# A change to a kernel

A Trainium2 kernel in raw Bass. Each change is traced through the code before it is run; then its result is given, and at the end why.

## The inputs

The reference program's inputs, by name, type and shape:

~~~text
x: float32 [8, 100, 256]
ctx_512: float32 [8, 361, 128]
L0_attn_Wk: float32 [256, 256]
L0_attn_bk: float32 [256]
L0_attn_Wv: float32 [256, 1024]
L0_attn_bv: float32 [1024]
L0_attn_Wf: float32 [1024, 256]
L0_attn_bf: float32 [256]
L0_xattn_Wq: float32 [256, 256]
L0_xattn_bq: float32 [256]
L0_xattn_Wk: float32 [128, 256]
L0_xattn_bk: float32 [256]
L0_xattn_Wv: float32 [128, 256]
L0_xattn_bv: float32 [256]
L0_ffn_W_shared: float32 [256, 256]
L0_ffn_b_shared: float32 [256]
L0_ffn_W_experts: float32 [8, 256, 256]
L0_ffn_b_experts: float32 [8, 256]
L0_ffn_W_router: float32 [8, 256]
L0_ffn_b_router: float32 [8]
L1_attn_w_qkv: float32 [768, 256]
L1_attn_w_proj: float32 [256, 256]
L1_attn_b_proj: float32 [256]
L1_xattn_Wq: float32 [256, 256]
L1_xattn_bq: float32 [256]
L1_xattn_Wk: float32 [128, 256]
L1_xattn_bk: float32 [256]
L1_xattn_Wv: float32 [128, 256]
L1_xattn_bv: float32 [256]
L1_xattn_Wo: float32 [256, 256]
L1_xattn_bo: float32 [256]
L1_ffn_centroids: float32 [8, 256]
L1_ffn_routing_bias: float32 [8]
L1_ffn_Wfc_r: float32 [8, 1024, 256]
L1_ffn_Wproj_r: float32 [8, 256, 1024]
L1_ffn_Wfc_sh: float32 [2, 1024, 256]
L1_ffn_Wproj_sh: float32 [2, 256, 1024]
L2_attn_w_qkv: float32 [256, 768]
L2_attn_b_qkv: float32 [768]
L2_attn_w_proj: float32 [256, 256]
L2_attn_b_proj: float32 [256]
L2_xattn_Wq: float32 [256, 1024]
L2_xattn_Wk: float32 [128, 1024]
L2_xattn_Wv: float32 [128, 1024]
L2_xattn_Wo: float32 [1024, 256]
L2_xattn_bo: float32 [256]
L2_ffn_w1_w: float32 [1024, 256]
L2_ffn_w1_s: float32 [1024]
L2_ffn_w2_w: float32 [1024, 256]
L2_ffn_w2_s: float32 [1024]
L2_ffn_h1_w: float32 [1024, 1024]
L2_ffn_h1_s: float32 [1024]
L2_ffn_h2_w: float32 [1024, 1024]
L2_ffn_h2_s: float32 [1024]
L2_ffn_w3_w: float32 [256, 1024]
L2_ffn_w3_s: float32 [256]
L3_attn_Wq: float32 [256, 256]
L3_attn_Wk: float32 [256, 64]
L3_attn_Wv: float32 [256, 64]
L3_attn_Wo: float32 [256, 256]
L3_xattn_Wq: float32 [256, 256]
L3_xattn_Wkv: float32 [512, 128]
L3_xattn_Wo: float32 [256, 256]
L3_ffn_gru_w_ih: float32 [3072, 256]
L3_ffn_gru_w_hh: float32 [3072, 1024]
L3_ffn_expr_w: float32 [1024, 256]
L3_ffn_ctx_w: float32 [1024, 256]
L3_ffn_ctx_b: float32 [1024]
L3_ffn_gate_w: float32 [8, 512, 256]
L3_ffn_up_w: float32 [8, 512, 256]
L3_ffn_down_w: float32 [8, 256, 512]
L3_ffn_shared_gate_w: float32 [512, 256]
L3_ffn_shared_up_w: float32 [512, 256]
L3_ffn_shared_down_w: float32 [256, 512]
~~~

## The kernel

This version passes the check below. Parts that the changes do not touch are left out, as marked.

~~~python
from contextlib import ExitStack, contextmanager
import numpy as np
import concourse.bass as bass
from concourse import mybir
F32 = mybir.dt.float32
I32 = mybir.dt.int32
ACT = mybir.ActivationFunctionType
ALU = mybir.AluOpType
AX = mybir.AxisListType.X
B, S, D, E = 8, 100, 256, 8
T = B * S
P = 128
C = D // P
NK, KR, KC = 361, 121, 3
NKP = KR * KC
CTX = 128
H = 16
HD = D // H
# ... lines 19 to 22 left out
HALF = T // 2
# ... lines 24 to 38 left out
WA, WA_N = packing(
# ... lines 40 to 45 left out
WB, WB_N = packing(
# ... lines 47 to 49 left out
WC, WC_N = packing(
# ... lines 51 to 55 left out
AT_WORK = 21500
# ... lines 57 to 65 left out
KINDS = dict(A=("first", "whole", "mixture", "turned", "cross"), B=("causal", "wide"), C=("band", "cross"))
# ... lines 67 to 72 left out
WB_USED = WB["r_bv"][0]
SMALL_LOADS = 10
PAIR_TILES = (T * 2 + E * (P - 1)) // P
TWO_HALVES = [(0, 0), (1, 0), (0, 1), (1, 1)] + [(f, half) for f in range(2, 8) for half in range(2)]
class Count:
    def __init__(self, eng, sems):
        self.eng, self.sems = eng, sems
        self.before, self.now = dict(d_evac=2, a_evac=2), {}
        self.lap, self.per, self.parity = None, {}, {"d": 0, "a": 0}
    def add(self, key, n=1):
        self.now[key] = self.now.get(key, 0) + n
        return self.now[key]
    def got(self, key):
        return self.now.get(key, 0)
    def value(self, key, n):
        value = self.before.get(key, 0) + n
# ... lines 89 to 92 left out
    def wait(self, key, n):
        self.eng.wait_ge(self.sems[key], self.value(key, n))
# ... lines 95 to 109 left out
def build(nc, dram, out):
    with ExitStack() as ctx:
        def sb(name, shape):
            return ctx.enter_context(nc.sbuf_tensor(name, shape, F32))
# ... lines 114 to 117 left out
        XNT = sb("XNT", [P, C, T])
        const = sb("const_sb", [P, CONST_N])
        arena = sb("arena", [P, ARENA])
# ... lines 121 to 124 left out
        small = sb("small", [S, 16, B, E])
        cent = sb("cent", [P, C * E])
# ... lines 127 to 130 left out
        rbias = sb("rbias", [S, E])
        banks = ctx.enter_context(nc.psum_tensor("banks", [P, 8, 512], F32))
        turned = scratch("turned", (B, D * S))
# ... lines 134 to 152 left out
        h0T = arena[:, AT_WORK:AT_WORK + 6400].rearrange("p (f t) -> p f t", f=8)
# ... lines 154 to 164 left out
        def block_of(at_, *dims):
            n_ = int(np.prod(dims))
            names_ = "abc"[:len(dims)]
            a = arena[:, at_:at_ + n_]
            return a if len(dims) == 1 else a.rearrange("p (%s) -> p %s" % (" ".join(names_), " ".join(names_)), **dict(zip(names_[:-1], dims)))
# ... lines 170 to 172 left out
        up_w = [block_of(a_, 2, 1024) for a_ in up_at[0]]
# ... lines 174 to 176 left out
        down_w = [block_of(a_, 8, D) for a_ in down_at[0]]
# ... lines 178 to 272 left out
        def room(n, start=None):
            nonlocal at
            if start is not None:
                at = start
            a = arena[:, at:at + n]
            at += n
            return a
# ... lines 280 to 289 left out
        mem = dict(A=common(WA_USED))
        here = mem["A"]
        here["ctx"] = room(B * NKP).rearrange("p (b k) -> p b k", b=B)
        here["vX"] = room(2 * KC * 512).rearrange("p (u c n) -> p u c n", u=2, c=KC)
        shared_at = at
        here["kS"] = room(4 * T).rearrange("p (c t) -> p c t", c=4)
        here["vA"] = room(2 * 1024).rearrange("p (u n) -> p u n", u=2)
# ... lines 297 to 303 stand in the diff
        gT = room(2 * S).rearrange("p (g s) -> p g s", g=2)
        f_b4 = room(D)
# ... lines 306 to 316 stand in the diff
        here["ctx"] = room(B * NKP, WB_USED).rearrange("p (b k) -> p b k", b=B)
        vbv = room(D)
        xbo_row = room(D)[0:1]
# ... lines 320 to 359 left out
        sem = {name: ctx.enter_context(nc.semaphore(name)) for name in names}
        block = ctx.enter_context(nc.Block())
        RING = {"d": 4, "a": 6}
        MARK = {}
# ... lines 364 to 370 left out
        def before(table, ph, i, own=0):
# ... lines 372 to 382 left out
        def columns_of(b, n=1):
            return slice(b * S, (b + n) * S)
# ... lines 385 to 388 left out
        def out_lag(kind):
            return 0 if kind == "mixture" else 2 if kind in ("turned", "first") else 1
        def unit_of(key):
            e, k = UNIT[key]
            return banks[:, 6 + e, :], "m_full%d" % e, "m_evac%d" % e, k
        def stored(i):
            return 16 * (i // 2 + 1)
        def drain_units(i, r):
# ... lines 397 to 402 stand in the diff
        def strip(j):
            return slice(32 * j, 32 * j + 32)
# ... lines 405 to 413 left out
        def _(pe):
            n = Count(pe, sem)
            def open_unit(ring):
                n.wait(ring + "_evac", n.got(ring + "_evac") - 1)
                bank = RING[ring] + n.parity[ring]
                n.parity[ring] ^= 1
                return banks[:, bank, :], n.add(ring + "_evac")
            def evacuated(ring, unit=None):
                n.wait(ring + "_evac", n.got(ring + "_evac") if unit is None else unit)
            def full(ring, last):
                last.then_inc(sem[ring + "_full"], 1)
                n.add(ring + "_full")
# ... lines 426 to 431 left out
            def tokens(ring, parts, cols, bias=None):
                u, k = open_unit(ring)
                for i, (a, b) in enumerate(parts):
                    last = nc.tensor.matmul(u[0:S, 0:cols], a, b, start=i == 0, stop=bias is None and i == len(parts) - 1)
                if bias is not None:
                    last = nc.tensor.matmul(u[0:S, 0:cols], ones[0:1, 0:S], bias, start=False, stop=True)
                full(ring, last)
                return k
            passed = {}
            def wait(name, value):
                if passed.get(name, 0) < value:
                    pe.wait_ge(sem[name], value)
                    passed[name] = value
            opened, ring, held = [0, 0], [1], []
            def open_m(*key):
                assert key not in UNIT, key
                e = 1 - held[0] if held else 1 - ring[0]
                ring[0] = e
                if opened[e]:
                    wait("m_evac%d" % e, opened[e])
                opened[e] += 1
                UNIT[key] = e, opened[e]
                return banks[:, 6 + e, :], "m_full%d" % e
            def need(*key):
                _, _, evac, value = unit_of(key)
                wait(evac, value)
# ... lines 458 to 471 left out
            def group_work(ph, i, r):
# ... lines 473 to 528 left out
                if (i, r) == next_at(ph):
                    turn_group(ph, len(KINDS[ph]), 0)
            def drain_unit(m):
                i, q = m // 6, m % 6
                u, full_ = open_m("C", "xw", i, q)
# ... lines 534 to 539 stand in the diff
                nc.tensor.matmul(u[:, 0:NK], w[:, c * P:(c + 1) * P], mem[ph]["ctx"][:, i % B, 0:NK], start=True, stop=True
                                 ).then_inc(sem[full_], 1)
            def values_of(ph, i, half):
                if kind_of(ph, i) == "whole":
                    w, keys = wa("x_wv").rearrange("p (h e) -> p h e", h=H), [slice(*e) for e in EXACT]
                else:
                    w = (wa("y_wv") if ph == "A" else wc("x_wv")).rearrange("p (h e) -> p h e", h=H)[:, :, 0:HD]
# ... lines 547 to 649 left out
                            last = nc.tensor.matmul(banks[0:S, 4 + jj, columns_of(c)], k_, q_, start=True, stop=True, skip_group_check=True)
                last.then_inc(sem["t_full"], 1)
# ... lines 652 to 657 stand in the diff
                for k in range(4):
                    for e in range(2):
# ... lines 660 to 663 left out
                u, full_ = open_m(ph, "sum", i, half)
# ... lines 665 to 709 left out
            def out_product(ph, i):
# ... lines 711 to 724 left out
                elif kind == "first":
                    wait("gelu", 2 * b + 2)
# ... lines 727 to 790 left out
                    nc.tensor.matmul(w[0:EXACT[c][1] - EXACT[c][0], :], mem[ph]["ctx"][:, j % B, slice(*EXACT[c])],
                                     wb("x_wv")[:, 512 * half:512 * half + 512], start=True, stop=True).then_inc(sem[full_], 1)
# ... lines 793 to 811 left out
            def stream(ph):
                for i in range(-3, items_of(ph) + 2):
                    if i == (-1 if ph == "C" else -3):
                        wait("set_done", 1 + "ABC".index(ph))
                    now, then = kind_of(ph, i), kind_of(ph, i + 1)
                    past, later = kind_of(ph, i - 1), kind_of(ph, i + 2)
                    if ph == "A" and later == "whole":
                        wait("l_wa", 32)
                        wait("l_ctxs", 16)
# ... lines 821 to 825 left out
                    for r in range(4):
# ... lines 827 to 845 left out
                        if units[:1] == [0]:
                            wait("l_gru", 16)
                            need(ph, "xT", len(KINDS[ph]), 0, 1)
                        if now == "cross":
# ... lines 850 to 855 stand in the diff
                            keys_of(ph, i + 2, r - 1)
                        if now == "cross":
# ... lines 858 to 892 left out
            def turn_rest(ph):
                wait("ln", norms_before(ph, len(KINDS[ph]), 1) + 1)
# ... lines 895 to 897 left out
            def all_features(ring, parts, half):
                u, k = open_unit(ring)
                for i, (w, x) in enumerate(parts):
                    last = nc.tensor.matmul(u[:, 0:HALF], w, x[:, half * HALF:(half + 1) * HALF],
                                            start=i == 0, stop=i == len(parts) - 1)
                full(ring, last)
                return k
# ... lines 905 to 917 stand in the diff
                return n.value("a_full", k)
            def sort_pairs(stage):
                pe.wait_ge(sem["picked"], stage + 1)
                u, _ = open_unit("d")
# ... lines 922 to 928 left out
            def turn_pairs(stage, t):
# ... lines 930 to 933 left out
                if t >= 2:
                    pe.wait_ge(sem["xt_evac"], stage * PAIR_TILES + t - 1)
# ... lines 936 to 939 left out
            def pairs_ready(stage, t):
                pe.wait_ge(sem["xt_evac"], stage * PAIR_TILES + t + 1)
# ... lines 942 to 954 left out
            def pairs_down(t, k):
                evacuated("a", k)
                pe.wait_ge(sem["l_down%d" % (t % 3)], load_of(0, t))
                u, k = open_unit("d")
                for f in range(8):
                    last = nc.tensor.matmul(u[:, 0:D], pair_h[:, t % 2, f, :], down_w[t % 3][:, f, :], start=f == 0, stop=f == 7)
                full("d", last)
# ... lines 962 to 978 stand in the diff
            RING["a"] = 2
            for t in range(PAIR_TILES + 1):
                if t + 1 < PAIR_TILES:
                    turn_pairs(0, t + 1)
                if t < PAIR_TILES:
# ... lines 984 to 987 left out
            pe.wait_ge(sem["l_up%d" % shared_slot], load_of(0, PAIR_TILES))
            features(up_w[shared_slot], range(16))
            evacuated("a")
            pe.wait_ge(sem["l_down%d" % shared_slot], load_of(0, PAIR_TILES))
            down(h0T, down_w[shared_slot], 8)
            pe.wait_ge(sem["l_wb"], 16 * 4)
            stream("B")
            pe.wait_ge(sem["l_w2"], 32)
            for q, (f, half) in enumerate(TWO_HALVES):
                if q == 2:
                    turn_rest("B")
                all_features("a", [(w1[:, kk, f * P:(f + 1) * P], XNT[:, kk, :]) for kk in range(C)], half)
                all_features("d", [(w2[:, kk, f * P:(f + 1) * P], XNT[:, kk, :]) for kk in range(C)], half)
            evacuated("d")
            MARK["slots"] = []
# ... lines 1003 to 1014 left out
            pe.wait_ge(sem["l_ctxs"], 48)
# ... lines 1016 to 1018 left out
            def token_products(i, w, units):
                rows = min(P, T - i * P)
                for q in range(units):
                    ring = "ad"[q % 2]
# ... lines 1023 to 1060 left out
            def step_of(i, turned):
                pe.wait_ge(sem["h_turned"], turned + 1)
                gates(i, 0, (0, 1, 2, 3), opens=True)
                gates(i, 1, (0, 1), opens=True)
                pe.wait_ge(sem["h_turned"], turned + 2)
# ... lines 1066 to 1131 left out
        def _(act):
# ... lines 1133 to 1139 left out
            def evac(dst, rows, cols, func=ACT.Copy, scale=1.0):
                nc.scalar.activation(dst, like(dst, take()[0:rows, 0:cols]), func, scale=scale).then_inc(sem["a_evac"], 1)
            def taken(*key):
                u, full_, evac_, value = unit_of(key)
                act.wait_ge(sem[full_], value)
                return u, evac_
            def evacuate(dst, rows, cols, *key, func=ACT.Copy, bias=0.0, scale=1.0):
                u, evac_ = taken(*key)
                nc.scalar.activation(dst, u[0:rows, 0:cols], func, bias=bias, scale=scale).then_inc(sem[evac_], 1)
            def group_work(ph, i, r):
                qA = mem[ph].get("qA")
                for s, kind in enumerate(KINDS[ph]):
                    for g in range(2):
# ... lines 1153 to 1157 left out
                        if kind == "band" and (at_, r) == (0, 3):
                            u, evac_ = taken(ph, s, g, "v")
# ... lines 1160 to 1199 left out
                if (i, r) == next_at(ph):
                    for kk in range(C):
                        u, evac_ = taken(ph, "xT", len(KINDS[ph]), 0, kk)
# ... lines 1203 to 1214 left out
            def values_of(ph, i, half):
                lo, hi, rows = ((0, 2, 120), (2, 3, KR))[half]
                u, evac_ = taken(ph, "vX", i, half)
# ... lines 1218 to 1268 left out
            def stream(ph):
                nc.scalar.preload_act_table(ACT.Exp)
                for i in range(-3, items_of(ph) + 2):
                    if i == (-1 if ph == "C" else -3):
                        act.wait_ge(sem["set_done"], 1 + "ABC".index(ph))
                    now, then = kind_of(ph, i), kind_of(ph, i + 1)
# ... lines 1275 to 1279 left out
                    for r in range(4):
# ... lines 1281 to 1292 left out
                        if now == "cross":
                            exponentials(ph, i, 2 * r + 1)
# ... lines 1295 to 1300 stand in the diff
                            nc.scalar.activation(XNT[:, :, columns_of(b)], u[:, 0:2 * S].rearrange("p (c q) -> p c q", c=C), ACT.Copy
                                                 ).then_inc(sem[evac_], 1)
                        if kind_of(ph, i - 2) == "turned" and r == 1:
                            u, evac_ = taken(ph, "oR", i - 2)
                            b = (i - 2) % B
                            nc.scalar.activation(XNT[:, :, columns_of(b)], u[:, 0:2 * S].rearrange("p (c q) -> p c q", c=C), ACT.Copy
                                                 ).then_inc(sem[evac_], 1)
# ... lines 1308 to 1310 left out
                        if past == "first" and r in (1, 2):
                            half = r - 1
                            act.wait_ge(sem["divided"], 2 * (i - 1) + half + 1)
                            for c in range(4 * half, 4 * half + 4):
# ... lines 1315 to 1321 stand in the diff
                            wide_step(ph, i, r, 1)
            evacuate(causalT[:, :], S, S, "A", "causalT")
            stream("A")
            def turned_rest():
                for b in range(4, B):
                    evac(XNT[:, :, b * S:(b + 1) * S], P, 2 * S)
# ... lines 1328 to 1339 stand in the diff
            RING["a"] = 2
            for t in range(PAIR_TILES):
                for half in range(2):
                    evac(pair_h[:, t % 2, 4 * half:4 * half + 4, :].rearrange("p f t -> p (f t)"), P, 512, ACT.Gelu)
            RING["a"] = 6
            features(range(16))
# ... lines 1346 to 1349 left out
            for q, (f, half) in enumerate(TWO_HALVES):
# ... lines 1351 to 1355 left out
                nc.scalar.activation(silu2[:, q % 2, :], u[:, 0:HALF], ACT.Silu, scale=s2[:, 0, f:f + 1]
                                     ).then_inc(sem["a_evac"], 1)
            for i in range(16):
                dst = h1T if i < 8 else h0T
                for half in range(2):
                    u = take()
                    nc.scalar.activation(dst[:, i % 8, half * HALF:(half + 1) * HALF], u[:, 0:HALF], ACT.Gelu,
                                         scale=s2[:, 2 + i // 8, i % 8:i % 8 + 1]).then_inc(sem["a_evac"], 1)
# ... lines 1364 to 1385 left out
            def gated_features(i):
# ... lines 1387 to 1389 left out
                nc.scalar.activation(silu3[:, i % 2, :], u[:, 0:HALF], ACT.Silu).then_inc(sem["a_evac"], 1)
            for i in range(8):
                gated_features(i)
            for t in range(PAIR_TILES):
# ... lines 1394 to 1397 left out
                if t == 14:
                    n.wait("gate_d", n.add("gate_d"))
                    nc.scalar.activation(small[:, 12, :, 0], small[:, 11, :, 0], ACT.Exp).then_inc(sem["gate_e"], 1)
                    n.add("gate_e")
        @block.vector
        def _(dve):
            n = Count(dve, sem)
            steps = [0]
            def step(ins):
                steps[0] += 1
                ins.then_inc(sem["v_step"], 1)
                dve.wait_ge(sem["v_step"], steps[0])
# ... lines 1410 to 1430 left out
            def emptied(last):
                last.then_inc(sem["d_evac"], 1)
            def own():
                n.wait("d_evac", n.got("d_evac"))
            def kernel_rows(u, chunks, width=S):
                return u[:, 0:chunks * width].rearrange("p (k s) -> p k s", k=chunks)
            def evac(dst, rows, cols):
                emptied(nc.vector.tensor_copy(dst, like(dst, take()[0:rows, 0:cols])))
# ... lines 1439 to 1484 left out
            def taken(*key):
                u, full_, evac_, value = unit_of(key)
                dve.wait_ge(sem[full_], value)
                return u, evac_
            def emptied_now(last, *key):
                _, _, evac_, value = unit_of(key)
# ... lines 1491 to 1503 left out
            def rotated(dst, key, scale, shift):
                rotations[0] += 1
                turn_c, turn_s = turn[:, rotations[0] % 2, 0:4 * S], turn[:, rotations[0] % 2, 4 * S:]
                for part, (name, t) in enumerate((("cos", turn_c), ("sin", turn_s))):
                    u, _ = taken(*key, part)
# ... lines 1509 to 1512 left out
            def group_work(ph, i, r):
                for s, kind in enumerate(KINDS[ph]):
                    for g in range(2):
# ... lines 1516 to 1520 left out
                        if kind == "mixture" and (at_, r) == (0, 3):
                            u, _ = taken(ph, s, g, "router")
# ... lines 1523 to 1549 left out
            def lower(ph, i):
                u, evac_ = taken(ph, "top", i)
# ... lines 1552 to 1565 left out
            def divided_half(ph, i, half):
                u, evac_ = taken(ph, "sum", i, half)
                inverse = one_over(ph, u, 0)
                signal(evac_)
                u, evac_ = taken(ph, "pv", i, half)
# ... lines 1571 to 1573 left out
            def divided(ph, i):
                kind, oT = kind_of(ph, i), mem[ph]["oT"]
                if kind == "whole":
                    u, _ = taken(ph, "pv", i)
# ... lines 1578 to 1581 left out
                elif kind != "turned":
                    u, evac_ = taken(ph, "pv", i)
                    inverse = one_over(ph, u, 16)
                    nc.vector.tensor_tensor(oT[:, 0:4 * S], u[:, 0:4 * S], inverse, ALU.mult).then_inc(sem[evac_], 1)
            def add_out(ph, i):
                u, _ = taken(ph, "out", i)
# ... lines 1588 to 1591 left out
            def drain_unit(m):
                i, q = m // 6, m % 6
                u, evac_ = taken("C", "xw", i, q)
                nc.vector.tensor_copy(xw_out[:, i % 2, 512 * q:512 * q + 512], u[:, :]).then_inc(sem[evac_], 1)
            def values_of(ph, i, half):
                whole = kind_of(ph, i) == "whole"
                u, evac_ = taken(ph, "vX", i, half)
# ... lines 1599 to 1605 left out
            def expert_pair(ph, i, j):
                b = i % B
                xs = X[:, b * D:(b + 1) * D]
                u, _ = taken(ph, "expert", i, j)
# ... lines 1610 to 1622 left out
            def own_values(ph, i):
                u, evac_ = taken(ph, "v", i, 0)
                dst = mem[ph]["vC"][0:S, i % 2, :].rearrange("p (h e) -> p h e", h=H)[:, :, 0:HD]
                nc.vector.tensor_tensor(dst, u[0:S, 0:D].rearrange("p (h e) -> p h e", h=H), vbv[0:S].rearrange("p (h e) -> p h e", h=H),
                                        ALU.add).then_inc(sem[evac_], 1)
            def first_values(ph, i, half):
                u, evac_ = taken(ph, "v", i, half)
                nc.vector.tensor_copy(mem[ph]["vA"][0:S, i % 2, 512 * half:512 * half + 512], u[0:S, 0:512]).then_inc(sem[evac_], 1)
            def wide_step(ph, i, r, e):
# ... lines 1632 to 1652 left out
                if 0 <= p + 8 < 8 * B and v_ < 6:
                    c, half = v_ // 2, v_ % 2
                    u_, evac_ = taken(ph, "vW", j, v_)
                    rows = EXACT[c][1] - EXACT[c][0]
                    nc.vector.tensor_copy(vW[0:rows, j % 2, c, 512 * half:512 * half + 512], u_[0:rows, :]).then_inc(sem[evac_], 1)
            def stream(ph):
                for i in range(-3, items_of(ph) + 2):
                    if i == (-1 if ph == "C" else -3):
                        dve.wait_ge(sem["set_done"], 1 + "ABC".index(ph))
                    now, then, past = kind_of(ph, i), kind_of(ph, i + 1), kind_of(ph, i - 1)
# ... lines 1663 to 1665 left out
                    for r in range(4):
# ... lines 1667 to 1698 left out
                        if past == "cross" and r == 1 or past in ("band", "causal", "wide") and r == 2:
                            add_out(ph, i - 1)
# ... lines 1701 to 1706 stand in the diff
                            add_out(ph, i - 2)
                            norm_after(ph, i - 2)
# ... lines 1709 to 1716 stand in the diff
                            wide_step(ph, i, r, 0)
                            wide_step(ph, i, r, 1)
            nc.vector.memset(stats[:, :, :], 0.0).then_inc(sem["d_evac"], 2)
            nc.vector.memset(small[:, :, :, :], 0.0).then_inc(sem["a_evac"], 2)
# ... lines 1721 to 1764 left out
            def pairs_chosen():
                nc.vector.tensor_tensor(chosen[:, 0:B], small[:, 8], small[:, 9], ALU.add).then_inc(sem["picked"], 1)
# ... lines 1767 to 1789 left out
            def shared_rows(then=None, batches=range(B)):
                for b in batches:
                    xs = X[:, b * D:(b + 1) * D]
                    emptied(nc.vector.tensor_tensor(xs, xs, take()[0:S, 0:D], ALU.add))
                    if then is not None:
                        own()
                        then(b)
                own()
            def pair_tiles(stage, between=lambda t: None):
                def turned(t):
                    dve.wait_ge(sem["xt_full"], stage * PAIR_TILES + t + 1)
# ... lines 1801 to 1817 left out
            def pairs_back(stage, then=lambda g: None):
                for g in range(4):
                    dve.wait_ge(sem["l_%s%d" % (("back", "fin")[stage], g)], 64 - 32 * stage)
                    for k in range(2):
                        for b in range(2 * g, 2 * g + 2):
                            xs = X[:, b * D:(b + 1) * D]
                            last = nc.vector.scalar_tensor_tensor(xs, pair_back[:, b, k, :], small[:, 5 + 2 * k, b, 0:1], xs, ALU.mult, ALU.add)
                        step(last)
                    then(g)
            phase_over()
# ... lines 1828 to 1838 stand in the diff
            pick_two(B, small[:, 0], small[:, 1])
# ... lines 1840 to 1850 stand in the diff
            phase_over()
            norm_rest("B")
            n.add("a_evac", -4)
            dve.wait_ge(sem["l_scales"], 16)
            for q, (f, half) in enumerate(TWO_HALVES):
# ... lines 1856 to 1873 left out
            n.wait("a_evac", n.got("a_evac"))
# ... lines 1875 to 2148 left out
        def _(pool):
            steps = [0]
            def step(ins):
                steps[0] += 1
                ins.then_inc(sem["g_step"], 1)
                pool.wait_ge(sem["g_step"], steps[0])
# ... lines 2155 to 2211 left out
            pool.wait_ge(sem["phase"], 1)
# ... lines 2213 to 2219 left out
            pool.wait_ge(sem["l_wb"], 16 * 4)
# ... lines 2221 to 2245 left out
            for t in range(PAIR_TILES):
                pool.wait_ge(sem["y_ready"], PAIR_TILES + t + 1)
# ... lines 2248 to 2252 left out
        def _(sp):
# ... lines 2254 to 2267 left out
            def row_of(name):
                at_, n_ = WA[name]
# ... lines 2270 to 2275 left out
            sp.dma_start(xbv, row_of("r_x_bv").rearrange("o n -> (o n)").partition_broadcast(P)).then_inc(sem["l_small"], 16)
            sp.dma_start(rtb, row_of("r_router").rearrange("o n -> (o n)").partition_broadcast(P)).then_inc(sem["l_small"], 16)
            sp.dma_start(ybv.rearrange("p (h e) -> p h e", h=H),
                         row_of("r_y_bv").rearrange("o (h e) -> (o h) e", h=H)[:, 0:HD].partition_broadcast(P)).then_inc(sem["l_small"], 16)
            sp.dma_start(abv, row_of("r_a_bv").rearrange("o (c p) -> p (o c)", p=P), allow_slow_non_contiguous=True).then_inc(sem["l_small"], 16)
            ctx_rows = dram["ctxT"].rearrange("(b p) k -> p b k", b=B)
            sp.dma_start(mem["A"]["ctx"], ctx_rows).then_inc(sem["l_ctxs"], 16)
# ... lines 2283 to 2286 left out
            sp.dma_start(cent[:, :], dram["centroids"]).then_inc(sem["l_rb"], 16)
            sp.dma_start(rbias[:, :], dram["routing_bias"].partition_broadcast(S)).then_inc(sem["l_rb"], 16)
            turned_rows = turned.rearrange("b (c p s) -> b p c s", c=C, p=P)
            turned_back = turned.rearrange("b (s d) -> b s d", s=S)
            for b in range(B):
                _, _, evac_, value = unit_of(("A", "pv", 3 * B + b))
                sp.wait_ge(sem[evac_], value)
                sp.dma_start(turned_rows[b], XNT[:, :, columns_of(b)]).then_inc(sem["o_turn"], 16)
                sp.wait_ge(sem["o_turn"], 16 * b + 16)
                if b >= 2:
                    _, full_, _, value = unit_of(("A", "oR", 3 * B + b - 2))
                    sp.wait_ge(sem[full_], value)
                sp.dma_start(XN[:, b * D:(b + 1) * D], turned_back[b]).then_inc(sem["turn%d" % (b % 2)], 16)
            fcs = dram["fc"].rearrange("(e p) n -> e p n", e=E1)
# ... lines 2301 to 2319 stand in the diff
            def load_up(stage, t):
                if t == 1 and stage == 0:
                    sp.wait_ge(sem["a_full"], MARK["shared1_up"])
                if t == shared_slot and stage == 1:
                    sp.wait_ge(sem["d_full"], MARK["shared3_up"])
                if t >= 3:
                    sp.wait_ge(sem["da"[stage == 0] + "_full"], MARK["up%d" % stage][t - 3])
                experts = (fcs, gus)[stage]
                sp.dma_start(words(up_at[stage][t % 3], 2048), experts[bass.ds(expert_of(stage, t), 1)].rearrange("o p n -> (o p) n")
                             if t < PAIR_TILES else experts[E + 1]).then_inc(sem["l_up%d" % (t % 3)], 16)
            def load_down(stage, t):
                if t == 1 and stage == 0:
                    sp.wait_ge(sem["d_full"], MARK["shared1_down"])
                if t >= 3:
                    sp.wait_ge(sem["d_full"], MARK["down%d" % stage][t - 3])
                experts, n_ = ((pjs, 2048), (dns, 1024))[stage]
                sp.dma_start(words(down_at[stage][t % 3], n_), experts[bass.ds(expert_of(stage, t), 1)].rearrange("o p n -> (o p) n")
                             if t < PAIR_TILES else experts[E + 1]).then_inc(sem["l_down%d" % (t % 3)], 16)
            def load_rows(stage, t):
                if t >= 3:
                    sp.wait_ge(sem["xt_full"], stage * PAIR_TILES + t - 2)
                sp.dma_start(pair_x[:, t % 3], pair_rows[t * P:t * P + P]).then_inc(sem["l_px%d" % (t % 3)], 16)
            def store_rows(stage, t):
                sp.wait_ge(sem["y_ready"], stage * PAIR_TILES + t + 1)
# ... lines 2344 to 2361 stand in the diff
            region_tiles = region_rows.rearrange("(t p) w -> t p w", p=P)
            def load_sorted(t):
                if t >= 5:
                    sp.wait_ge(sem["xt_full"], PAIR_TILES + t - 4)
# ... lines 2366 to 2368 left out
            def region_transfers():
# ... lines 2370 to 2388 left out
                for i in range(2):
                    sp.wait_ge(sem["l_pv%d" % i], rows_of(0, PAIR_TILES - 2 + i, 2))
                for g in range(4):
                    for k in range(2):
                        rows = pair_vals[1 + k * T:1 + (k + 1) * T].rearrange("(s b) d -> s b d", b=B)
                        sp.dma_start(pair_back[:, 2 * g:2 * g + 2, k], rows[:, 2 * g:2 * g + 2]).then_inc(sem["l_fin%d" % g], 16)
# ... lines 2395 to 2400 stand in the diff
            blank_at = WA["r_a_bv"][0]
            blank = dram["WA"][1:113, blank_at:blank_at + 8 * (D + 1)]
            sp.dma_start(region_rows.rearrange("(e q r) w -> q e (r w)", q=112, r=8), blank.unsqueeze(1).to_broadcast([112, E, 8 * (D + 1)])
                         ).then_inc(sem["l_fill"], 16)
            sp.wait_ge(sem["phase"], 3)
            load(arena[:, 6400:6432], "s2", "l_scales")
            load(arena[:, 4096:6144], "w3", "l_w3")
            sp.dma_start(w3s[0:S, :], dram["w3s"].partition_broadcast(S)).then_inc(sem["l_w3"], 16)
            def load_last_pair():
                load(arena[:, AT_WC:AT_WC + WC_N], "WC", "l_wc")
                sp.dma_start(mem["C"]["ctx"], ctx_rows).then_inc(sem["l_ctxs"], 16)
# ... lines 2412 to 2418 left out
                at_wo, _ = WC["wo"]
# ... lines 2420 to 2423 left out
            for i in range(16):
                if i >= 4:
                    sp.wait_ge(sem["a_evac"], MARK["slots"][i - 4])
# ... lines 2427 to 2442 left out
            for key in (("C", 0, 1, "q", 3, 1), ("C", 1, 1, "q", 3)):
                _, full_, _, value = unit_of(key)
                sp.wait_ge(sem[full_], value)
            load(cw.rearrange("p k g -> p (k g)"), "ctx_w", "l_cw")
            load_whh([(j, early_whh // 4, early_whh % 4) for j in range(4)])
            def store_drained(i):
                for q in (4, 5):
                    _, _, evac_, value = unit_of(("C", "xw", i, q))
                    sp.wait_ge(sem[evac_], value)
# ... lines 2452 to 2454 left out
            sp.wait_ge(sem["phase"], 4)
# ... lines 2456 to 2477 left out
                sp.wait_ge(sem["a_evac"], MARK["xw"]["a_evac"] + units)
# ... lines 2479 to 2539 left out
                sp.wait_ge(sem["phase"], 5 + g)
# ... lines 2541 to 2578 left out
def layouts(a):
# ... lines 2580 to 2597 left out
    wb = dict(
# ... lines 2599 to 2601 left out
        r_bv=pad_heads(bb[None, 2 * D:])[0], r_bo=a["L2_attn_b_proj"], r_x_bo=z("bo"))
# ... lines 2603 to 2622 left out
    return dict(
        const=pack(CONST, CONST_N, constants()), x=a["x"], ctxT=context.reshape(B * CTX, NKP),
        WA=pack(WA, WA_N, wa), WB=pack(WB, WB_N, wb), WC=pack(WC, WC_N, wc),
# ... lines 2626 to 2634 left out
def kernel(**inputs):
# ... lines 2636 to 2639 left out
    dram = {name: nc.dram_tensor(name, m.shape, F32, kind="ExternalInput").ap() for name, m in arrays.items()}
# ... lines 2641 to 2643 left out
~~~

## The check

Each version is built for the chip and then run in the instruction-level simulator with its race detector on. The run must end, and the outputs must be finite and agree with the reference within bounds. A version can fail by a data race, a semaphore race, a deadlock, NaN or inf, wrong values, a read of memory that it has not written, or a refusal by the build. The simulator fills memory that was never written with NaN and refuses most reads of bytes that still belong to an earlier tile. The race detector takes semaphore waits and drains, with what follows from them, as order. Queue order serves between TensorE's matmuls and transposes, except in the row-tile case below; on another engine it does not order a compute instruction's write after an earlier compute instruction's read, whatever the distance. It also counts as data races, when nothing orders them, two engines on one PSUM bank and 32-partition quadrant, reads included; two matmuls from different row tiles of one tiling mode into one bank and quadrant; and two Pool instructions in which different Q7 cores both read or both write the same 16 partitions, the cores being counted from each operand's start partition. A wait on an engine's compute instruction covers its earlier compute instructions. Most reads of SBUF or PSUM bytes last written under another tensor's name are refused, padding included.

## Change 1, to the kernel above

~~~diff
--- before.py
+++ after.py
@@ -297,7 +297,10 @@
         shared_end = at
         here["kX"] = room(3 * 4 * NK, shared_at).rearrange("p (u c k) -> p u c k", u=3, c=4)
         assert at <= shared_end
-        k1 = room(2 * C * NK, shared_end).rearrange("p (u c k) -> p u c k", u=2, c=C)
+        ybv = room(D, shared_end)
+        yq = room(4)
+        yk = room(4)
+        k1 = room(2 * C * NK).rearrange("p (u c k) -> p u c k", u=2, c=C)
         v1 = room(2 * KC * D).rearrange("p (u c n) -> p u c n", u=2, c=KC)
         P1 = here["pT"][0:S, 4000:4000 + 2 * NKP].rearrange("p (u k) -> p u k", u=2)
         gates4 = room(2 * P)[0:S].rearrange("p (g b e) -> p g b e", g=2, b=4)
@@ -306,11 +309,8 @@
         bf_row = room(D)[0:1]
         bo_row = room(D)[0:1]
         xbv = room(D)
-        ybv = room(D)
         rtb = room(E)
         abv = room(8)
-        yq = room(4)
-        yk = room(4)
         ak = room(4)
         assert at <= ARENA, at
         mem["B"] = here = {}
@@ -397,6 +397,9 @@
             return {(15, r): range(2 * r, 2 * r + 2), (16, 0): range(8, 11), (16, 1): range(11, 14), (16, 2): range(14, 16), (16, 3): range(16, 18)
                     }.get((i, r), ())
         DRAINED = 3
+        early_h = block_of(WB_USED, 8, HALF)
+        def early_units(i, r):
+            return {(38, 1): (0,), (38, 3): (1,), (39, 0): (2,), (39, 1): (3,), (39, 2): (4,), (39, 3): (5,), (40, 0): (6, 7)}.get((i, r), ())
         def key_chunk(c):
             return slice(120 * c, 120 * c + KR)
         EXACT = ((0, 121), (121, 241), (241, 361))
@@ -534,6 +537,14 @@
                 for kk in range(C):
                     last = nc.tensor.matmul(u[:, :], XNT[:, kk, i * P:i * P + P], wih_flat[:, kk, 512 * q:512 * q + 512], start=kk == 0, stop=kk == C - 1)
                 last.then_inc(sem[full_], 1)
+            def early_unit(m):
+                if m == 0:
+                    wait("l_shared", 16)
+                    need("A", "xT", len(KINDS["A"]), 0, 1)
+                u, full_ = open_m("A", "shared", m)
+                for kk in range(C):
+                    last = nc.tensor.matmul(u[:, 0:HALF], up_w[1][:, kk, m * P:m * P + P], XNT[:, kk, 0:HALF], start=kk == 0, stop=kk == C - 1)
+                last.then_inc(sem[full_], 1)
             def keys_of(ph, i, c):
                 w = wa("x_wk") if kind_of(ph, i) == "whole" else wa("y_wk") if ph == "A" else wc("x_wk")
                 u, full_ = open_m(ph, "kX", i, c)
@@ -652,6 +663,7 @@
             def weighted_half(ph, i, half):
                 m = mem[ph]
                 wait("t_free", before(TILES_OF, ph, i + 1))
+                need(ph, "v", i, 0)
                 need(ph, "v", i, 1)
                 by_head = m["pT"][0:S, i % 2 * H * S:(i % 2 + 1) * H * S].rearrange("p (j c q) -> p j c q", j=4, c=4)
                 u, full_ = open_m(ph, "pv", i, half)
@@ -850,6 +862,8 @@
                             key_rows(ph, i, 2 * r)
                             if units:
                                 drain_unit(units.pop(0))
+                        for m in early_units(i, r) if ph == "A" else ():
+                            early_unit(m)
                         if later == "cross":
                             keys_of(ph, i + 2, r)
                         if later == "whole" and r in (1, 2):
@@ -905,13 +919,14 @@
             def down(hid, w, chunks, of=columns_of):
                 for b in range(B):
                     tokens("d", [(hid[:, f, of(b)], w[:, f, :]) for f in range(chunks)], D)
-            def router_rows(w):
-                u, _ = open_unit("d")
-                for b in range(B):
+            def router_rows(ring, batches):
+                w = cent[:, :].rearrange("p (k e) -> p k e", k=C)
+                u, _ = open_unit(ring)
+                for n_, b in enumerate(batches):
                     for kk in range(C):
-                        last = nc.tensor.matmul(u[0:S, b * E:(b + 1) * E], XNT[:, kk, b * S:(b + 1) * S], w[:, kk, :],
+                        last = nc.tensor.matmul(u[0:S, n_ * E:(n_ + 1) * E], XNT[:, kk, columns_of(b)], w[:, kk, :],
                                                 start=kk == 0, stop=kk == C - 1)
-                full("d", last)
+                full(ring, last)
             def features(w, units):
                 for i in units:
                     k = all_features("a", [(w[:, kk, i // 2 * P:i // 2 * P + P], XNT[:, kk, :]) for kk in range(C)], i % 2)
@@ -962,17 +977,22 @@
                 MARK["down0"].append(n.value("d_full", k))
             for name in ("up0", "down0", "up1", "down1"):
                 MARK[name] = []
-            pe.wait_ge(sem["l_shared"], 16)
-            features(up_w[1], range(0, 8, 2))
+            def shared_row(b):
+                hid = early_h if b < 4 else h0T
+                tokens("d", [(hid[:, f, columns_of(b)], down_w[1][:, f, :]) for f in range(8)], D)
+            pe.wait_ge(sem["l_rb"], 32)
+            router_rows("a", range(4))
+            pe.wait_ge(sem["l_shared"], 32)
+            pe.wait_ge(sem["gelu"], 2 * B + 1)
+            shared_row(0)
             turn_rest("A")
-            pe.wait_ge(sem["l_rb"], 32)
-            router_rows(cent[:, :].rearrange("p (k e) -> p k e", k=C))
+            router_rows("d", range(4, B))
             features(up_w[1], range(1, 8, 2))
             sort_pairs(0)
-            MARK["shared1_up"] = features(up_w[1], range(8, 16))
+            MARK["shared1_up"] = features(up_w[1], range(9, 16, 2))
             evacuated("a")
-            pe.wait_ge(sem["l_shared"], 32)
-            down(h0T, down_w[1], 8)
+            for b in range(1, B):
+                shared_row(b)
             MARK["shared1_down"] = n.value("d_full", n.got("d_evac"))
             turn_pairs(0, 0)
             ups = []
@@ -1295,6 +1315,15 @@
                         for m in drain_units(i, r) if ph == "C" else ():
                             if m >= 11:
                                 drain_unit(m)
+                        if ph == "A" and (i, r) == (40, 0):
+                            for m in early_units(i, r):
+                                evacuate(early_h[:, m, :], P, HALF, "A", "shared", m, func=ACT.Gelu)
+                            for m in (4, 5):
+                                _, _, evac_, value = unit_of(("A", "shared", m))
+                                act.wait_ge(sem[evac_], value)
+                            for m in range(6):
+                                last = nc.scalar.activation(early_h[:, m, :], early_h[:, m, :], ACT.Gelu)
+                            last.then_inc(sem["gelu"], 1)
                         if past == "turned" and r == 0:
                             u, evac_ = taken(ph, "pv", i - 1)
                             b = (i - 1) % B
@@ -1315,7 +1344,7 @@
                                 o_ = mem[ph]["oT"][:, columns_of(c)]
                                 last = nc.scalar.activation(o_, o_, ACT.Gelu, bias=abv[:, c:c + 1])
                             last.then_inc(sem["gelu"], 1)
-                        if then == "turned" and r == 2:
+                        if then in ("first", "turned") and r == 2:
                             own_values(ph, i + 1, 0)
                         if ph == "B":
                             wide_step(ph, i, r, 0)
@@ -1328,12 +1357,11 @@
             def features(units):
                 for i in units:
                     evac(h0T[:, i // 2, i % 2 * HALF:i % 2 * HALF + HALF], P, HALF, ACT.Gelu)
-            features(range(0, 8, 2))
+            evac(small[:, 14, 0:4], S, 4 * E)
             turned_rest()
             act.wait_ge(sem["raw"], 1)
             nc.scalar.activation(small[:, 0:2], small[:, 14:16], ACT.Sigmoid).then_inc(sem["raw"], 1)
-            features(range(1, 8, 2))
-            features(range(8, 16))
+            features(range(1, 16, 2))
             n.wait("gate_d", n.add("gate_d"))
             nc.scalar.activation(small[:, 12, :, 0], small[:, 11, :, 0], ACT.Exp).then_inc(sem["gate_e"], 1)
             n.add("gate_e")
@@ -1701,6 +1729,9 @@
                             norm_after(ph, i - 1)
                         for m in units:
                             drain_unit(m)
+                        for m in early_units(i, r) if ph == "A" and i < 40 else ():
+                            u, evac_ = taken("A", "shared", m)
+                            nc.vector.tensor_copy(early_h[:, m, :], u[:, 0:HALF]).then_inc(sem[evac_], 1)
                         if (then == "whole" or then == "cross" and ph == "A") and r in (1, 2):
                             values_of(ph, i + 1, r - 1)
                         if kind_of(ph, i - 2) == "turned" and r == 2:
@@ -1709,8 +1740,8 @@
                         group_work(ph, i, r)
                         if then == "causal" and r == 2:
                             own_values(ph, i + 1)
-                        if then == "first" and r >= 2:
-                            first_values(ph, i + 1, r - 2)
+                        if then == "first" and r == 3:
+                            first_values(ph, i + 1, 1)
                         if r == 3 and then in ("first", "band", "cross", "causal"):
                             lower(ph, i + 1)
                         if ph == "B":
@@ -1828,11 +1859,14 @@
             norm_rest("A")
             step(nc.vector.tensor_tensor(X[:, :], X[:, :], XN[:, :], ALU.add))
             sort_tables()
+            shared_rows(batches=range(1))
             dve.wait_ge(sem["l_rb"], 32)
             u = take()
-            raw = u[0:S, 0:B * E].rearrange("p (b e) -> p b e", b=B)
-            step(nc.vector.tensor_copy(small[:, 14], raw))
-            emptied(nc.vector.tensor_tensor(small[:, 15], raw, rbias[:, :].unsqueeze(1).to_broadcast([S, B, E]), ALU.add))
+            emptied(nc.vector.tensor_copy(small[:, 14, 4:B], u[0:S, 0:4 * E].rearrange("p (b e) -> p b e", b=4)))
+            own()
+            n.add("a_evac", 1)
+            n.wait("a_evac", n.got("a_evac"))
+            step(nc.vector.tensor_tensor(small[:, 15], small[:, 14], rbias[:, :].unsqueeze(1).to_broadcast([S, B, E]), ALU.add))
             n.wait("d_evac", n.got("d_evac"))
             signal("raw")
             dve.wait_ge(sem["raw"], 2)
@@ -1840,11 +1874,11 @@
             pairs_chosen()
             pairs_placed()
             shares(B)
-            shared_rows()
+            shared_rows(batches=range(1, B))
             pair_tiles(0)
             pairs_back(0)
             shared_rows(statistics)
-            n.add("a_evac", 32 + 2 * PAIR_TILES)
+            n.add("a_evac", 24 + 2 * PAIR_TILES)
             phase_over()
             dve.wait_ge(sem["l_wb"], 16 * 4)
             stream("B")
@@ -2301,19 +2335,17 @@
             pjs = dram["pj"].rearrange("(e p) n -> e p n", e=E1)
             words = lambda at_, n_: arena[:, at_:at_ + n_]
             sp.dma_start(words(up_at[0][1], 2048), fcs[E]).then_inc(sem["l_shared"], 16)
-            sp.wait_ge(sem["phase"], 1)
+            _, _, evac_, value = unit_of(("A", "out", 4 * B - 1))
+            sp.wait_ge(sem[evac_], value)
             sp.wait_ge(sem["l_shared"], 16)
             sp.dma_start(words(down_at[0][1], 2048), pjs[E]).then_inc(sem["l_shared"], 16)
+            sp.wait_ge(sem["phase"], 1)
             sp.wait_ge(sem["zero_set"], 1)
             sp.dma_start(pair_rows.rearrange("(t p) d -> p t d", p=P), pair_y[:, 0].unsqueeze(1).to_broadcast([P, PAIR_TILES, D])
                          ).then_inc(sem["l_zero"], 16)
             sp.dma_start(arena[:, 0:WB_USED], dram["WB"][:, 0:WB_USED]).then_inc(sem["l_wb"], 16)
             bias_of = lambda name: dram["WB"][0:1, WB[name][0]:WB[name][0] + WB[name][1]]
-            sp.dma_start(vbv.rearrange("p (h e) -> p h e", h=H),
-                         bias_of("r_bv").rearrange("o (h e) -> (o h) e", h=H)[:, 0:HD].partition_broadcast(P)).then_inc(sem["l_wb"], 16)
-            sp.dma_start(xbo_row, bias_of("r_x_bo")).then_inc(sem["l_wb"], 16)
-            sp.dma_start(mem["B"]["ctx"], ctx_rows).then_inc(sem["l_ctxs"], 16)
-            sp.wait_ge(sem["l_wb"], 48)
+            sp.wait_ge(sem["l_wb"], 16)
             sp.dma_start(arena[16:17, WB["wo"][0]:WB["wo"][0] + D], bias_of("r_bo")).then_inc(sem["l_wb"], 16)
             def expert_of(stage, t):
                 return sp.value_load((tiles_i, expert_il)[stage][0:1, t:t + 1], min_val=0, max_val=E - 1)
@@ -2344,18 +2376,20 @@
                 sp.dma_start(pair_outs[t * P:t * P + P], pair_y[:, t % 2]).then_inc(sem["l_py%d" % (t % 2)], 16)
             def tile_transfers(stage, last):
                 sp.wait_ge(sem["tiles_known"], stage + 1)
-                for t in range(2):
+                for t in (0, 2):
                     load_up(stage, t)
                     load_down(stage, t)
+                load_up(stage, 1)
                 sp.wait_ge(sem["l_sorted"], 16 * 16 * (stage + 1))
                 for t in range(3):
                     load_rows(stage, t)
+                load_down(stage, 1)
                 for t in range(PAIR_TILES + 2):
-                    if t + 2 <= last:
+                    if 3 <= t + 2 <= last:
                         load_up(stage, t + 2)
                     if t + 3 < PAIR_TILES:
                         load_rows(stage, t + 3)
-                    if t + 2 <= last:
+                    if 3 <= t + 2 <= last:
                         load_down(stage, t + 2)
                     if t >= 2:
                         store_rows(stage, t - 2)
@@ -2395,6 +2429,10 @@
             gus = dram["gu"].rearrange("(e p) n -> e p n", e=E3)
             dns = dram["dn"].rearrange("(e p) n -> e p n", e=E3)
             tile_transfers(0, PAIR_TILES)
+            sp.dma_start(vbv.rearrange("p (h e) -> p h e", h=H),
+                         bias_of("r_bv").rearrange("o (h e) -> (o h) e", h=H)[:, 0:HD].partition_broadcast(P)).then_inc(sem["l_wb"], 16)
+            sp.dma_start(xbo_row, bias_of("r_x_bo")).then_inc(sem["l_wb"], 16)
+            sp.dma_start(mem["B"]["ctx"], ctx_rows).then_inc(sem["l_ctxs"], 16)
             sp.wait_ge(sem["phase"], 2)
             load(arena[:, AT_W12:AT_W12 + 2048], "w1", "l_w2")
             load(arena[:, AT_W12 + 2048:AT_W12 + 4096], "w2", "l_w2")
~~~

### Trace

1. Hunks in order.
   - Allocation: `ybv`, `yq`, `yk` move to `shared_end`; `k1` and what follows, up to `xbv`, move up 264 columns. `rtb` and `abv` move up 8 and `ak` stays.
   - `early_h`, 8 × 400 columns at `WB_USED`; `early_units` schedule.
   - PE `early_unit`: m units in banks 6/7, `l_shared` 16, `up_w[1]`, `XNT[:, kk, 0:400]`.
   - `weighted_half`: extra `need(ph, "v", i, 0)`.
   - PE stream calls `early_unit`.
   - `router_rows` split over a ring and batches.
   - PE tail: router on "a", `shared_row(0)`, then the rest; `gelu` and `l_shared` waits.
   - ACT stream: Gelu into `early_h`, `gelu` +1; `own_values` for "first".
   - ACT tail: evacuates into `small[:, 14, 0:4]`, then features 1..15 odd.
   - DVE stream: copies into `early_h`; `first_values` for half 1 only.
   - DVE tail: split shared rows, routing, `a_evac` counts.
   - SP: down load earlier, `vbv`, `xbo_row` and ctx B later, tile load order.

2. Allocation. 256 + 4 + 4 = 264 added before `k1` and 264 removed later, so the final `at` is unchanged. `kX` must end by `shared_end`, so the new places lie outside `kS`, `vA` and `kX`. The DMA into `ybv` still writes it through the same name. `f_b4` and `bo_row` move too, through names alone. Closed inside the allocation. The offsets of `up_at[0][1]` and `down_at[0][1]` are left out.

3. Schedule. The map gives (38,1):0, (38,3):1, (39,0..3):2..5, (40,0):6,7. PE opens ("A","shared",0..7) once each. DVE takes 0..5 under `i < 40`; ACT takes 6,7 at (40,0). Each of the 8 units has exactly one evacuation. The engines are traced after PE, so `unit_of` finds the keys.

4. Inputs of the early units. `up_w[1]` is covered by `wait("l_shared", 16)`; only one increment is outstanding there, since SP waits for 16 before the second DMA. `XNT` columns 0:400 are batches 0..3, ready after `need("A", "xT", 5, 0, 1)`; ACT evacuates kk=0 before kk=1 and a wait on kk=1 covers it. Is the key known at (38,1)? `turn_group` runs at `next_at(ph)`, whose body is left out. Item 35 ends group 0 and its `out` with lag 1 falls at i=36, so (38,1) is plausible. Not settled by printed lines.

5. Can `early_h` overwrite something alive? Its 3200 columns lie inside the old ctx B (2904), `vbv` (256) and the first 40 columns of `xbo_row`. The old code loaded those while stage 0 tiles were in use, so stage 0 slots avoid the range. In stream A, ctx A is above `WA_USED` and the WA weights below it. By (38,1) keys are done (`keys_of(i + 2)` last runs at i=37), while item 39's values and the output products remain. The packing of WA is left out, so the overlap with a live `y_` weight cannot be formed.

6. Ordering of `early_h` contents. ACT evacuates 6 and 7 with Gelu, then waits for the evac values of 4 and 5, then applies Gelu in place to 0..5. Unit 5's evacuation is on DVE, and that wait covers DVE's copies 0..4. PE could open 6 and 7 only after 4 and 5 were evacuated, so those waits cannot block. `last.then_inc(sem["gelu"], 1)` then brings `gelu` to 2·8+1 = 17, as only "first" items add 2 each. PE waits for `2 * B + 1` before `shared_row(0)`, and this covers ACT's earlier 6 and 7. Closed.

7. PSUM at the stream's end. `shared_row(0)` now uses bank 4 earlier than `turn_rest`, whose `ln` wait used to precede it. Could ACT still be reading scores in banks 4/5? Exponentials of item 39 run at i=39, and the `gelu` increment is later on ACT at (40,0), so the wait covers them. The a ring starts at bank 6, shared with m units. The first a unit followed the stream before as well, and the protecting lines at the end of `stream` are left out. Gelu is waited for only after the router unit, so it does not help there. Nothing printed shows a missing order that the change introduced.

8. "first" values. Half 0 is now evacuated by ACT, half 1 by DVE. One wait on half 1 would no longer cover half 0; the added `need(ph, "v", i, 0)` does. For the reuse of `vA[:, i % 2]`, ACT waits for the unit's full increment, which covers PE's earlier products. ACT's `own_values(ph, i, half)` body is left out, but it takes a half and already serves "turned".

9. Ring counts. PE a order: router, 4 turns, features 1,3,5,7, then 9,11,13,15. ACT: `evac(small[:, 14, 0:4], S, 4 * E)`, `turned_rest` (4), `features(range(1, 16, 2))` (8). They match. Total with pairs 40 and last features 16 is 1+4+8+40+16 = 69. DVE adds 1 and 24+40 = 65, leaving 4. The old total was 4+16+40+16 = 76 against 72, leaving 4 too; `n.add("a_evac", -4)` after `norm_rest("B")` suggests that `norm_rest` adds them. So DVE waits for 5 units, router and turns.
   PE d order: shared 0, router 4..7, sort, shared 1..7. DVE: `shared_rows(batches=range(1))`, router take, placing, `shared_rows(batches=range(1, B))`. They match.

10. Routing. `small[:, 14, 0:4]` is ACT's, `4:B` DVE's. DVE runs `own()` and the `a_evac` wait before `small[:, 15] = small[:, 14] + rbias`, a step. ACT's sigmoid waits for `raw` 1. Each batch's router group closes before the next starts, in disjoint columns, so clearing bits while keeping data does no harm. The Trainium skill's PSUM page says a `first_mm` clears bits over the bank, not data; no earlier group is still accumulating. Closed.

11. Shared hidden. `shared_row` reads `early_h` for b<4, columns 0..399, and `h0T` for b≥4, columns 400..799, which odd feature units write. `evacuated("a")` precedes rows 1..7; `shared_row(0)` needs only `early_h` and `l_shared` 32. Closed.

12. SP down load. It waits for the evac of item 31's `out`, near i=33, instead of `phase` 1. Cross items 32..39 still run, which is why `ybv`, `yq`, `yk` moved. `k1`, `v1` and the gates belong to kinds already finished. Exact overlap is unprinted.

13. Late B loads. `l_wb`: WB 16, `r_bo` 32, then `vbv` and `xbo_row` to 64. The `r_bo` write waits for 16 with only WB in flight, so it follows the load it patches. Consumers wait for 64. Does a circle form? SP sends the last two after `tile_transfers(0, PAIR_TILES)`. DVE waits for 64 only after `pairs_back(0)`; PE after the second shared down. Pool waits for 64 after left-out lines, which would have to hold its stage 0 row moves; likely but unseen. `early_h` is last read by row 3, before `shared1_down`, on which `load_down(0, 1)` waits, so ctx B and `vbv` cannot overtake it. Closed.

14. Tile order. PAIR_TILES = (1600+1016)//128 = 20. Loads 0 and 2 go first, `load_up` 1 waits for `shared1_up`, `load_down` 1 for `shared1_down`. The loop loads 3..20 under `3 <= t + 2`, so each tile once and each slot in rising order. Slot 2 is loaded while shared rows run from slot 1, `early_h` and `h0T`; the last shared expert uses `h0T` with slot 2, so these are disjoint. The only printed call is stage 0. PE's shared work from slot 1 never waits on these loads, so no cycle.

15. Weighing. Every count and wait that is printed closes. The riskiest new access is the in-place Gelu of `early_h` followed by PE's read, closed by `pe.wait_ge(sem["gelu"], 2 * B + 1)`. The remaining risk is overlap of `early_h` or the early down load with live phase A data, and the Pool's position, all in unprinted lines. The forecast is a pass, with a data race as the leading alternative.

Verdict before the run: it passes the check (chance of passing: 70 in 100).

### Result

The version failed with a data race.

~~~text
RaceCondition: Single-core race (core 0)
READ(arena) without proper synchronization with prior op WRITE(arena) that updates l_ctxs to 32, but this READ only waited on l_ctxs >= 16. The prior op is SDMA packets on HWDGE queue of SP (qSPDynamicHW) engines 0,1,2,3,4,5,6,7,8,9,10,11,12,13,14,15 (#127 on engine 0).
Prior Instruction I-20482 :  SP DMACopy out=[dt.float32@arena_set+10248:[[43400, 128], [363, 8], [1, 363]]] in=[dt.float32@ctxT_set:[[363, 128], [46464, 8], [1, 363]]] queue=qSPDynamicHW mode=Copy oob_is_err=True cce_op=AluOpType.bypass single_packet=False ant_dge_precooked=True  update:S[l_ctxs]+=16
Current Instruction I-4206 :  PE Matmult out=[dt.float32@banks_set+3072:[[4096, 121], [1, 512]]] in=[dt.float32@arena_set+7176:[[43400, 128], [1, 512]], dt.float32@arena_set+10248:[[43400, 128], [1, 121]]] start_tensor_calc=True stop_tensor_calc=True tile_size=(128, 128) tile_position=(0, 0)  update:S[m_full0]++1
~~~

## Trying a fix

The read I-4206 is a TensorE product in stream B: 121 columns from 10248, which are `mem["B"]["ctx"]`, against `wb("x_wv")`, into bank 6. The write I-20482 loads that context and brings `l_ctxs` from 16 to 32. The printed PE waits on `l_ctxs` are 16 in stream A and 48 later. Before stream B it waits only for `l_wb` 64, which does not count this load. Formerly the load preceded the stage 0 tile loads, whose completions, which PE awaited, likely covered it. Change 1 moved it behind `tile_transfers(0, PAIR_TILES)`, after those loads and after both `l_wb` loads. PE needs a wait for 32 before `stream("B")`; moving the load back would overwrite `early_h`. The two moved bias loads are counted in `l_wb`, so they need no mending.

~~~diff
--- before.py
+++ after.py
@@ -1012,4 +1012,5 @@
             down(h0T, down_w[shared_slot], 8)
             pe.wait_ge(sem["l_wb"], 16 * 4)
+            pe.wait_ge(sem["l_ctxs"], 32)
             stream("B")
             pe.wait_ge(sem["l_w2"], 32)
~~~

The count 32 is the load of context A plus that of context B, so every product of stream B then follows the load. The third load comes after `phase` 3, hence likely after this wait, and cannot fill the count early. SP issues the second load before it waits for `phase` 2, so the new wait adds no printed circle. No ring count or space changes. The remaining risk is a later fault that this race hid, in stream B or after it. Chance of passing: 86 in 100.

The patched version passed the check.

The pass confirms that the missing wait on `l_ctxs` was the fault, and shows no second one; the patched version was not run on a chip. It does not test what covered the load before. The patch cures the fault and keeps the late load; PE now starts stream B only after that load has landed. A wait of 32 directly before the printed `wb("x_wv")` products would serve too if no left-out line of stream B reads that context earlier.

## Why change 1 failed

The deciding rule is the Trainium skill's DMA page: a semaphore increment lands after every earlier write from its SDMA engine, so a wait for the full count of a later transfer on the same queue that uses all 16 engines covers an earlier load. Before the change the waits on the stage 0 tile loads likely protected these lines. A chip could be harmed too, because PE may read old `early_h` bytes as context (not run).

The trace in hindsight. Step 13 went wrong. It summed `l_wb` to 64, wrote "Consumers wait for 64", and closed with "ctx B and `vbv` cannot overtake it". That settles only the overwrite of `early_h`; the read of ctx after its load was never tested, and ctx does not increment `l_wb` at all. The printed lines show it: ctx carries `.then_inc(sem["l_ctxs"], 16)`, and the failing version has only `pe.wait_ge(sem["l_wb"], 16 * 4)` directly before `stream("B")`, where the patched version adds the wait for 32.

Step 15 rested on step 13, so its "Every count and wait that is printed closes" is false: no printed wait closes the read of context B. It named a data race as the alternative, but placed it in overlaps with phase A data and in the Pool's position, not here. The counts of steps 9 and 14 stand on recount.

To carry over. When a DMA is moved later on its queue, list each reader of its destination and find a wait on that DMA's own semaphore, or on a transfer still issued after it on the same queue and on all of its SDMA engines; a load without a wait of its own may have been covered only by the transfers that used to follow it.
